# A change to a kernel

A Trainium2 kernel in raw Bass. Each change is traced through the code before it is run; then its result is given, and at the end why.

## The inputs

From the reference program:

~~~python
kernel_name = 'mk_gnn_resnorm_d2_gnn_r8_0cd9f9'
~~~

The reference program's inputs, by name, type and shape:

~~~text
x: float32 [12500, 128]
src: int32 [400000]
dst: int32 [400000]
edge_attr_64: float32 [400000, 64]
edge_weight: float32 [400000]
node_vec: float32 [12500]
L0_gnn_time_w: float32 [32]
L0_gnn_time_b: float32 [32]
L0_gnn_Wq: float32 [128, 128]
L0_gnn_bq: float32 [128]
L0_gnn_Wk: float32 [128, 128]
L0_gnn_bk: float32 [128]
L0_gnn_Wv: float32 [128, 128]
L0_gnn_bv: float32 [128]
L0_gnn_We: float32 [96, 128]
L0_gnn_Wskip: float32 [128, 128]
L0_gnn_bskip: float32 [128]
L1_gnn_W: float32 [128, 128]
L1_gnn_b: float32 [128]
~~~

## The kernel

This version passes the check below. Parts that the changes do not touch are left out, as marked.

~~~python
from contextlib import ExitStack
import numpy as np
import concourse.bass as bass
from concourse import mybir
F32 = mybir.dt.float32
I32 = mybir.dt.int32
BF16 = mybir.dt.bfloat16
ALU = mybir.AluOpType
ACT = mybir.ActivationFunctionType
AX = mybir.AxisListType
P = 128
G = 4
UNROLL = 8
# ... lines 14 to 16 left out
PI = float(np.pi)
TWO_PI_HI = 6.28125
TWO_PI_LO = 2.0 * PI - TWO_PI_HI
PI_BELOW = float(np.nextafter(np.float32(PI), np.float32(0)))
def build(nc, x, src, dst, attr, weight, node_vec, time_w, time_b, Wq, bq, Wk, bk, Wv, bv, We, Wskip, bskip, W1, b1, out):
    N, C = x.shape
    E, MSG = attr.shape
    TD = time_w.shape[0]
    HEADS, CH = 2, C // 2
    KV = 2 * C + 1
    NB = -(-N // P)
# ... lines 28 to 30 left out
    ST = -(-TILES // G)
    LASTBASE = E - G * P
    PADT = ST * G - TILES
    STEPS = -(-(ST + NB - 1) // UNROLL) * UNROLL
    COLS = (STEPS - NB + 1) * G
    NT = TILES // P
    TREST = TILES - NT * P
    HB = CH + 1
    FB = 7
    assert G == 4 and C == P and NB % FB == 0 and E % P == 0 and STEPS % UNROLL == 0 and (NB // FB) % 2 == 0
    ctx = ExitStack()
    with ctx:
        def sb(name, shape, dt=F32):
            return ctx.enter_context(nc.sbuf_tensor(name, shape, dt))
        def sem(name):
            return ctx.enter_context(nc.semaphore(name))
        def sems(name, n):
            return [sem(f"{name}{i}") for i in range(n)]
# ... lines 49 to 51 left out
        h_d = nc.dram_tensor("h_scratch", (NPAD, C), F32).ap()
        CLEAR = -(-(NB + 1) // (STEPS // UNROLL))
        part_d = [nc.dram_tensor(f"part_scratch{g}", (CLEAR * (STEPS // UNROLL) * P, C), F32).ap() for g in range(G)]
        icol_i = sb("icol_i", [P, 1], I32)
        irow = sb("irow", [P, P])
        icol = sb("icol", [P, 1])
        ident = sb("ident", [P, P])
        ones = sb("ones", [P, P])
        zero = sb("zero", [P, 1])
        minus_big = sb("minus_big", [P, 1])
        eps = sb("eps", [P, 1])
        We1 = sb("We1", [TD + MSG, C])
        wrow = sb("wrow", [P, TD])
        brow = sb("brow", [P, TD])
        W1T = sb("W1T", [P, C])
        b1b = sb("b1b", [P, C])
        earlier = sb("earlier", [P, P])
        spare = sb("spare", [P, 1])
        zrow = sb("zrow", [P, C])
        tables = sb("tables", [P, 3, COLS])
# ... lines 72 to 80 stand in the diff
        acc = sb("acc", [P, NB * HEADS * HB])
        KS, QS = 8, 4
        kv = sb("kv", [P, KS, G, KV])
        kv_flat = kv[:, :, :, :].rearrange("p s g c -> p (s g c)")
        idx = sb("idx", [P, KS, G], I32)
        rel_dst = sb("rel_dst", [P, KS, G])
        src_f = sb("src_f", [P, KS, G])
        twins = sb("twins", [P, 2, G])
        wt = sb("wt", [P, KS, G])
        feat = sb("feat", [P, KS, G, TD + MSG])
        feat_flat = feat[:, :, :, :].rearrange("p s g c -> p (s g c)")
        qb = sb("qb", [P, QS, C])
        oh = sb("oh", [P, KS, G, P])
        ohT = sb("ohT", [P, QS, G * P])
        penT = sb("penT", [P, 2, G * P])
# ... lines 96 to 104 stand in the diff
        junk = sb("junk", [P, 2, G * P], BF16)
        m_tile = sb("m_tile", [P, 2, HEADS])
        m_new = sb("m_new", [P, QS, HEADS])
# ... lines 108 to 114 stand in the diff
        f_y, f_out = ([kv_flat[:, KS * G * C + (2 * a + j) * W7:KS * G * C + (2 * a + j + 1) * W7] for j in range(2)] for a in range(2))
        f_part = [[acc[:, (G * j + g) * W7:(G * j + g + 1) * W7] for g in range(G)] for j in range(2)]
        aggT = mix[:, 0:2, :]
        oh_flat = oh[:, :, :, :].rearrange("p s g n -> p (s g n)")
        opening = [0]
        def view(n):
            opening[0] += n
            return oh_flat[:, opening[0] - n:opening[0]]
        istep_i = view(STEPS).bitcast(I32)
        istep = view(STEPS)
        W1n = view(C)
        last_upd = view(P)
        lu_t = view(NB)
        xT = view(2 * P).rearrange("p (k n) -> p k n", k=2)
        stage = view(6 * P).rearrange("p (k a e) -> p k a e", k=2, a=3)
        RAW = (NT + 1) * P
        raw = acc[:, 0:3 * RAW].rearrange("p (a c) -> p a c", a=3)
        raw_i = acc[:, 0:3 * RAW].bitcast(I32).rearrange("p (a c) -> p a c", a=3)
        W, bias = kv_flat[:, 0:4 * C], kv_flat[:, 4 * C:8 * C]
        NODE = 4 * C + 1
# ... lines 135 to 140 left out
        mv = sb("mv", [P, 2, FB, 2])
        std = sb("std", [P, 2, FB])
        rstd = sb("rstd", [P, 2, FB])
        banks = [ctx.enter_context(nc.psum_tensor(f"bank{i}", [P, 512], F32)) for i in range(8)]
        ohT_ps = banks[0]
        featT_ps = banks[1][0:TD + MSG, :]
        e_ps, q_ps = banks[2], banks[3]
        row_ps = [banks[4], banks[5]]
        agg_ps, me_ps = banks[6][:, 0:HEADS * HB], banks[7][:, 0:G * HEADS]
        s_iota, s_const, s_load, s_ident = sem("s_iota"), sem("s_const"), sem("s_load"), sem("s_ident")
        s_const2 = sem("s_const2")
        s_w1t, s_w1c = sem("s_w1t"), sem("s_w1c")
        s_tl = sem("s_tl")
        s_tc, s_tp, s_tw = sem("s_tc"), sem("s_tp"), sem("s_tw")
        s_last, s_cmp, s_walk, s_blk, s_tab = sem("s_last"), sem("s_cmp"), sem("s_walk"), sem("s_blk"), sem("s_tab")
        s_lu, s_lut, s_luc = sem("s_lu"), sem("s_lut"), sem("s_luc")
        s_xin, s_xlast = sems("s_xin", 2), sem("s_xlast")
        s_xt, s_xtc, s_proj, s_node, s_xsk = sem("s_xt"), sem("s_xtc"), sem("s_proj"), sem("s_node"), sem("s_xsk")
        s_nout = sems("s_nout", 2)
        s_idx, s_gather = sem("s_idx"), sems("s_gather", KS)
# ... lines 161 to 167 stand in the diff
        s_clear = sem("s_clear")
        s_fin, s_fout = sems("s_fin", 2), sems("s_fout", 2)
        s_f = sems("s_f", 2)
        s_fsq = sem("s_fsq")
        s_fdone = sem("s_fdone")
        s_zero = sem("s_zero")
        s_take1, s_woh, s_srow, s_same, s_twin, s_idx1 = (sem("s_take1"), sem("s_woh"), sem("s_srow"), sem("s_same"),
                                                          sem("s_twin"), sem("s_idx1"))
        s_h, s_mix, s_mixc, s_sum, s_rows, s_scat = (sems("s_h", QS), sem("s_mix"), sem("s_mixc"), sem("s_sum"),
                                                     sem("s_rows"), sems("s_scat", G))
        s_spare = sem("s_spare")
        s_gin, s_pin, s_gout = sems("s_gin", 2), sems("s_pin", 2), sems("s_gout", 2)
        s_at, s_atc, s_lin, s_lind = sem("s_at"), sem("s_atc"), sem("s_lin"), sem("s_lind")
        s_gb, s_gst, s_gv, s_gsq, s_gr, s_gdone = (sem("s_gb"), sem("s_gst"), sem("s_gv"), sem("s_gsq"), sem("s_gr"), sem("s_gdone"))
        N_LOADS = 13
        F_PARTS = 7
        HALF = (range(0, 4), range(4, FB))
        PIECE = 8
        ANG = 5
        FG = NB // FB
        def wait(eng, s, value):
            if not isinstance(value, int) or value > 0:
                eng.wait_ge(s, value)
        class Step:
# ... lines 192 to 194 left out
            def before(self, n):
                return self.s - n + 1
# ... lines 197 to 200 left out
        LOOPS = STEPS // UNROLL
        def exists(st):
            return not isinstance(st.s, int) or 0 <= st.s < STEPS
        def encodings(st):
            return feat[:, st.k:st.k + BATCH, :, 0:TD].rearrange("p s g c -> p (s g) c")
        def at(i, k, *stages):
            for stage_of, ahead in stages:
                if exists(Step(i, k + ahead)):
                    stage_of(Step(i, k + ahead))
# ... lines 210 to 231 left out
        assert all(min(UNROLL * r + UNROLL - 1, NB - 1) // FB <= 2 * r + 1 for r in range(FG // 2)) and FG // 2 < LOOPS - 1
        def second_layer(eng, close, body):
            close(0, True)
            body(0)
            with eng.Fori(1, FG // 2 - 1) as i:
                close(i, True)
                body(i)
            close(FG // 2 - 1, False)
            body(FG // 2 - 1)
            with eng.Fori(FG // 2, LOOPS - 1) as i:
                body(i)
            body(LOOPS - 1)
        def node_rounds(eng, body):
            body(0)
            with eng.Fori(1, FG // 2 - 1) as i:
                body(i)
            body(FG // 2 - 1)
# ... lines 249 to 254 left out
        def _(sp):
# ... lines 256 to 259 left out
                    sp.dma_start(to[:, lo:hi, :], v[lo * P * P:hi * P * P].rearrange("(j t e) -> t j e", t=P, e=P)).then_inc(s_tl, 16)
                sp.dma_start(to[0:TREST, NT, :], v[NT * P * P:E].rearrange("(t e) -> t e", e=P)).then_inc(s_tl, 16)
            sp.wait_ge(s_const, 1)
            sp.dma_start(last_upd[0:NB - 1, :], node_vec[0:N - TAIL].rearrange("(b n) -> b n", n=P)).then_inc(s_lu, 16)
            sp.dma_start(last_upd[NB - 1:NB, 0:TAIL], node_vec[N - TAIL:N].rearrange("(a n) -> a n", a=1)).then_inc(s_lu, 16)
            for j, (w, b) in enumerate(((Wq, bq), (Wskip, bskip), (Wk, bk), (Wv, bv))):
                sp.dma_start(W[:, j * C:(j + 1) * C], w).then_inc(s_load, 16)
                sp.dma_start(bias[:, j * C:(j + 1) * C], b.rearrange("(a c) -> a c", a=1).to_broadcast([P, C])).then_inc(s_load, 16)
            sp.dma_start(We1[:, :], We).then_inc(s_load, 16)
            for row, v in ((wrow, time_w), (brow, time_b)):
                sp.dma_start(row[:, :], v.rearrange("(a d) -> a d", a=1).to_broadcast([P, TD])).then_inc(s_load, 16)
            sp.dma_start(W1n[:, :], W1).then_inc(s_load, 16)
            sp.dma_start(b1b[:, :], b1.rearrange("(a c) -> a c", a=1).to_broadcast([P, C])).then_inc(s_load, 16)
            def node_load(g, k):
                sp.dma_start(node_x[:, k, :, :], rows_of(x, g)).then_inc(s_xin[k], 16)
            def node_store(g, k):
                sp.wait_ge(s_xsk, g + 1)
                for d, lo, hi in ((q_d, 0, C), (xs_d, C, 2 * C), (kv_d, 2 * C, NODE)):
                    sp.dma_start(rows_of(d, g), node_row[:, k, :, lo:hi]).then_inc(s_nout[k], 16)
            node_load(0, 0)
# ... lines 280 to 295 stand in the diff
            sp.wait_ge(s_proj, NB)
            def step_loads(i):
                for part in part_d:
                    sp.dma_start(part[bass.ds(i * (CLEAR * P), CLEAR * P), :].rearrange("(j p) c -> p j c", p=P),
                                 zrow[:, :].unsqueeze(1).to_broadcast([P, CLEAR, C])).then_inc(s_zero, 16)
                for k in range(UNROLL):
                    st = Step(i, k)
                    row = sp.value_load(row_i[0:1, bass.ds(st.s, 1)], min_val=0, max_val=LASTBASE)
                    blk = sp.value_load(blk_i[0:1, bass.ds(st.s, 1)], min_val=0, max_val=NB - 1)
                    wait(sp, s_feat, st.before(KS))
                    sp.dma_start(feat[:, k, :, TD:TD + MSG], attr[bass.ds(row, G * P), :].rearrange("(g p) c -> p g c", p=P)).then_inc(s_msg[k], 16)
                    wait(sp, s_qg, st.before(QS))
                    sp.dma_start(qb[:, k % QS, :], q_d[bass.ds(blk * P, P), :]).then_inc(s_q[k % QS], 16)
            rounds(sp, step_loads)
            sp.wait_ge(s_acc, STEPS)
            def close0_load(g, k):
                sp.dma_start(as_blocks(f_in[k]), rows_of(xs_d, g)).then_inc(s_fin[k], 16)
            def close0_store(g, k):
                sp.wait_ge(s_fdone, g + 1)
                sp.dma_start(rows_of(h_d, g), as_blocks(f_out[k])).then_inc(s_fout[k], 16)
# ... lines 316 to 324 left out
            def block_loads(i):
                for k in range(UNROLL):
                    st = Step(i, k)
                    blk = sp.value_load(blk_i[0:1, bass.ds(st.s, 1)], min_val=0, max_val=NB - 1)
                    wait(sp, s_sum, st.before(QS))
                    sp.dma_start(qb[:, k % QS, :], h_d[bass.ds(blk * P, P), :]).then_inc(s_h[k % QS], 16)
            second_layer(sp, close0, block_loads)
            for g in range(G):
                sp.wait_ge(s_scat[g], 16 * STEPS)
# ... lines 334 to 340 left out
            with sp.Fori(0, FG // 2 - 1) as i:
# ... lines 342 to 345 left out
            close1_store(FG - 2, 0)
            sp.wait_ge(s_gdone, FG)
            sp.dma_start(out[full:full + (FB - 1) * P, :].rearrange("(j p) c -> p j c", p=P),
                         as_blocks(f_out[1])[:, 0:FB - 1, :]).then_inc(s_gout[1], 16)
            sp.dma_start(out[N - TAIL:N, :], as_blocks(f_out[1])[0:TAIL, FB - 1, :]).then_inc(s_gout[1], 16)
            sp.wait_ge(s_gout[0], 16 * (FG // 2))
            sp.wait_ge(s_gout[1], 16 * (FG // 2) + 16)
        @block.gpsimd
        def _(pool):
            pool.iota(icol_i[:, :], pattern=[[0, 1]], base=0, channel_multiplier=1).then_inc(s_iota, 1)
            pool.iota(istep_i[:, :], pattern=[[1, STEPS]], base=0, channel_multiplier=0).then_inc(s_iota, 1)
            for k in range(2):
                pool.wait_ge(s_nout[k], 48 * (FG // 2))
            pool.wait_ge(s_tab, 1)
            def take_stage(st):
                k = st.k
                col = pool.value_load(col_i[0:1, bass.ds(st.s, 1)], min_val=0, max_val=COLS - G)
                wait(pool, s_oh, st.before(KS))
                wait(pool, s_arg, 1 + 3 * (st.batch() - KS // BATCH))
                pool.tensor_copy(idx[:, k, :], src_t[:, bass.ds(col, G)])
                pool.tensor_copy(wt[:, k, :], wt_t[:, bass.ds(col, G)])
                pool.tensor_tensor(rel_dst[:, k, :], dst_t[:, bass.ds(col, G)], base_of[:, bass.ds(st.s, 1)].to_broadcast([P, G]),
                                   ALU.subtract).then_inc(s_idx, 1)
# ... lines 369 to 375 stand in the diff
                                            bass.IndirectOffsetOnAxis(ap=idx[:, k, g:g + 1], axis=0)).then_inc(s_gather[k], 16)
            def arg_stage(st):
                a, done = encodings(st), 3 * st.batch()
                pool.wait_ge(s_idx, st.s + BATCH)
                for j in range(BATCH):
                    pool.wait_ge(s_gather[st.k + j], 16 * G * st.use(KS))
                pool.tensor_tensor(rel[:, :], kv[:, st.k:st.k + BATCH, :, 2 * C].rearrange("p s g -> p (s g)"),
                                   wt[:, st.k:st.k + BATCH, :].rearrange("p s g -> p (s g)"), ALU.subtract).then_inc(s_arg, 1)
                pool.wait_ge(s_arg, done + 1)
                if not isinstance(st.s, int) or st.s >= KS:
                    pool.wait_ge(s_feat, st.s + BATCH - KS + 1)
                pool.tensor_tensor(a, rel[:, :].unsqueeze(2).to_broadcast([P, BATCH * G, TD]),
                                   wrow[:, :].unsqueeze(1).to_broadcast([P, BATCH * G, TD]), ALU.mult).then_inc(s_arg, 1)
                pool.wait_ge(s_arg, done + 2)
                pool.tensor_tensor(a, a, brow[:, :].unsqueeze(1).to_broadcast([P, BATCH * G, TD]), ALU.add).then_inc(s_arg, 1)
            def gathers(i):
                for k in range(UNROLL):
                    at(i, k, (take_stage, 1), (gather_stage, 0))
                    if k % BATCH == 0:
                        at(i, k, (arg_stage, -BATCH))
# ... lines 396 to 399 left out
            def scatters(i):
                for k in range(UNROLL):
# ... lines 402 to 404 left out
                    for g in range(G):
                        wait(pool, s_scat[g], 16 * st.s)
                        pool.nop(nofuse=True)
                        pool.indirect_dma_start(part_d[g], bass.IndirectOffsetOnAxis(ap=idx[:, k, g:g + 1], axis=0),
                                                sum_ring[:, k, g, :], None, compute_op=ALU.add).then_inc(s_scat[g], 16)
            rounds(pool, scatters)
        @block.tensor
        def _(pe):
# ... lines 413 to 425 left out
            pe.matmul(banks[0][:, 0:half], ident[:, P - 1:P].to_broadcast([P, P]), last_col[:, 0:half], start=True, stop=True).then_inc(s_last, 1)
            pe.matmul(banks[1][:, 0:ST - 1 - half], ident[:, P - 1:P].to_broadcast([P, P]), last_col[:, half:ST - 1], start=True, stop=True).then_inc(s_last, 1)
            pe.wait_ge(s_walk, 1)
            for j in range(2):
                w = STEPS // 2
# ... lines 431 to 434 left out
            def turned(i, n):
                b, k = 2 * FB * i + n, n // FB
                if n % FB == 0:
                    if isinstance(i, int) and 2 * i + k == FG - 1:
# ... lines 439 to 443 left out
            def project(i):
                for n in range(2 * FB):
# ... lines 446 to 448 left out
                    elif not isinstance(i, int) or i < FG // 2 - 1:
                        turned(i + 1, 0)
                    pe.wait_ge(s_xtc, b + 1)
                    wait(pe, s_node, b - 1)
                    pe.matmul(banks[6 + n % 2][:, :], xT[:, n % 2, :], W[:, :], start=True, stop=True).then_inc(s_proj, 1)
            turned(0, 0)
            node_rounds(pe, project)
            def me_stage(st):
                k, r = st.k, st.k % QS
                pe.wait_ge(s_mnew, st.s + 1)
                wait(pe, s_shift, st.s)
                for g in range(G):
                    op = pe.matmul(me_ps[:, g * HEADS:(g + 1) * HEADS], ohT[:, r, g * P:(g + 1) * P], m_new[:, r, :], start=True, stop=True)
                op.then_inc(s_me, 1)
            def feat_stage(st):
                pe.wait_ge(s_msg[st.k], 16 * st.use(KS))
                pe.wait_ge(s_enc, st.batch() + 1)
                wait(pe, s_featc, st.s)
                for g in range(G):
                    op = pe.transpose(featT_ps[:, g * P:(g + 1) * P], feat[:, st.k, g, :], ident[:, :])
# ... lines 469 to 475 stand in the diff
            def q_stage(st):
                r = st.k % QS
                pe.wait_ge(s_q[r], 16 * st.use(QS))
                pe.wait_ge(s_ohtc, st.s + 1)
                wait(pe, s_alpha, st.s)
                for g in range(G):
                    op = pe.matmul(q_ps[:, g * P:(g + 1) * P], ohT[:, r, g * P:(g + 1) * P], qb[:, r, :], start=True, stop=True)
                op.then_inc(s_qg, 1)
            def sum_stage(st):
                k, r = st.k, st.k % QS
                pe.wait_ge(s_wv, st.s + 1)
                wait(pe, s_acc, st.s)
                for g in range(G):
                    op = pe.matmul(agg_ps, oh[:, k, g, :], wv[:, k % 2, g, :, :].rearrange("p h c -> p (h c)"),
                                   start=(g == 0), stop=(g == G - 1))
                op.then_inc(s_agg, 1)
            def row_stage(st):
                r = st.k % QS
                pe.wait_ge(s_alpha, st.s + 1)
                for h in range(HEADS):
                    wait(pe, s_mx, HEADS * (st.s - 1) + h + 1)
                    for g in range(G):
                        op = pe.transpose(row_ps[h][:, g * P:(g + 1) * P], alpha[:, r, g, h:h + 1].to_broadcast([P, P]), ident[:, :])
# ... lines 499 to 505 left out
            def body(i):
                for k in range(UNROLL):
                    at(i, k, (feat_stage, 5), (me_stage, 2), (oht_stage, 6), (e_stage, 5), (q_stage, 5), (row_stage, 4), (sum_stage, 1))
            pipeline(pe, body)
            def row1_stage(st):
                pe.wait_ge(s_take1, st.s + 1)
                wait(pe, s_same, st.s)
                for g in range(G):
                    op = pe.transpose(banks[0][:, g * P:(g + 1) * P], src_f[:, st.k, g:g + 1].to_broadcast([P, P]), ident[:, :])
# ... lines 515 to 523 left out
            def sum1_stage(st):
# ... lines 525 to 527 left out
                wait(pe, s_rows, st.before(2))
                for g in range(G):
                    op = pe.matmul(banks[2 + st.k % 2][:, g * P:(g + 1) * P], mix[:, r, g * P:(g + 1) * P], qb[:, r, :], start=True, stop=True)
# ... lines 531 to 552 left out
            def close1(i):
                for n in range(4):
# ... lines 555 to 557 left out
                    elif not isinstance(i, int) or i < FG // 2 - 1:
# ... lines 559 to 567 left out
        def _(act):
            act.wait_ge(s_clear, 1)
            def table_round(j, k, n):
                act.wait_ge(s_tp, j + 1)
                pieces = [(0, n - G + PADT, 0), (n - G + PADT, n, PADT)] if n < P and PADT else [(0, n, 0)]
                for lo, hi, shift in pieces:
                    op = act.activation(tables[:, :, bass.ds(j * P + lo + shift, hi - lo)],
                                        banks[k][:, 0:3 * P].rearrange("p (a t) -> p a t", a=3)[:, :, lo:hi], ACT.Copy)
                op.then_inc(s_tw, 1)
            table_rounds(act, table_round)
            act.wait_ge(s_lut, 1)
            act.activation(lu_t, banks[2][:, 0:NB], ACT.Copy).then_inc(s_luc, 1)
            act.wait_ge(s_w1t, 1)
            act.activation(W1T[:, :], banks[5][:, 0:C], ACT.Copy).then_inc(s_w1c, 1)
            def turned(i):
                for n in range(2 * FB):
                    b = 2 * FB * i + n
                    act.wait_ge(s_xt, b + 1)
                    wait(act, s_proj, b - 1)
                    act.activation(xT[:, n % 2, :], banks[n % 2][:, 0:P], ACT.Copy).then_inc(s_xtc, 1)
            node_rounds(act, turned)
            def keep_stage(st):
                act.wait_ge(s_drop, st.s + 1)
                wait(act, s_acc, st.before(QS))
                act.activation(keep[:, st.k % QS, :], m_drop[:, st.k % QS, :], ACT.Exp, bias=zero[:, :]).then_inc(s_keep, 1)
            def exp_stage(st):
                k = st.k % 2
                act.wait_ge(s_shift, st.s + 1)
                wait(act, s_agg, st.before(2))
# ... lines 597 to 606 stand in the diff
                act.wait_ge(s_feat, st.s + 1)
                wait(act, s_e, st.before(2))
                act.activation(featT[:, st.k % 2, :], featT_ps, ACT.Copy).then_inc(s_featc, 1)
            def sine_stage(st):
                act.wait_ge(s_ang, ANG * (st.batch() + 1))
                enc = encodings(st)
                act.activation(enc, enc, ACT.Sin, bias=zero[:, :]).then_inc(s_enc, 1)
            def ohtc_stage(st):
                r = st.k % QS
                act.wait_ge(s_oht, st.s + 1)
                wait(act, s_me, st.before(QS))
                act.activation(ohT[:, r, :], ohT_ps[:, :], ACT.Copy).then_inc(s_ohtc, 1)
            def pen_stage(st):
                act.wait_ge(s_ohtc, st.s + 1)
                wait(act, s_mx, HEADS * st.before(2))
                act.activation(penT[:, st.k % 2, :], ohT[:, st.k % QS, :], ACT.Identity, scale=BIG, bias=minus_big[:, :]).then_inc(s_pen, 1)
            def body(i):
                for k in range(UNROLL):
                    sines = [(sine_stage, 6)] if k % BATCH == 2 else []
                    at(i, k, (featc_stage, 5), (weigh_stage, 1), (keep_stage, 2), *sines, (exp_stage, 2), (ohtc_stage, 6), (pen_stage, 4))
# ... lines 627 to 635 left out
            def mix_stage(st):
                r = st.k % QS
                act.wait_ge(s_mix, st.s + 1)
                wait(act, s_sum, st.before(QS))
                act.activation(mix[:, r, :], banks[1][:, :], ACT.Copy).then_inc(s_mixc, 1)
            def rows_out(st):
                act.wait_ge(s_sum, st.s + 1)
                for g in range(G):
                    wait(act, s_scat[g], 16 * st.before(KS))
                act.activation(sum_ring[:, st.k, :, :].rearrange("p g c -> p (g c)"), banks[2 + st.k % 2][:, :], ACT.Copy).then_inc(s_rows, 1)
            def body1(i):
                for k in range(UNROLL):
                    at(i, k, (mix_stage, 1), (rows_out, 0))
            mix_stage(Step(0, 0))
            second_layer(act, close0, body1)
            def load_parts(g, k):
                for part, to in zip(part_d, f_part[k]):
                    act.dma_start(as_blocks(to), rows_of(part, g)).then_inc(s_pin[k], 16)
# ... lines 654 to 656 left out
            def close1(i):
                for k in range(2):
                    g = 2 * i + k
                    for h in range(2):
# ... lines 661 to 663 left out
                        act.activation(aggT[:, h, 0:n], banks[2 + h][:, 0:n], ACT.Copy).then_inc(s_atc, 1)
                    if not isinstance(i, int) or i < FG // 2 - 1:
# ... lines 666 to 668 left out
            for g in range(G):
                act.wait_ge(s_scat[g], 16 * STEPS)
# ... lines 671 to 673 left out
            root1(FG - 1, 1)
        @block.vector
        def _(dve):
# ... lines 677 to 685 left out
            dve.memset(dst_t[:, (ST - 1) * G:COLS], float(4 * NPAD)).then_inc(s_clear, 1)
# ... lines 687 to 689 left out
            dve.tensor_copy(istep[:, :], istep_i[:, :]).then_inc(s_const, 1)
            dve.wait_ge(s_const, 2)
            dve.tensor_scalar(spare[:, :], icol[:, :], float(NPAD), None, ALU.add)
# ... lines 693 to 697 left out
                dve.tensor_copy(stage[0:n, k, 0:2, :], raw_i[0:n, 0:2, bass.ds(j * P, P)])
                dve.tensor_copy(stage[0:n, k, 2, :], raw[0:n, 2, bass.ds(j * P, P)]).then_inc(s_tc, 1)
            dve.wait_ge(s_tl, 16 * 3 * (-(-NT // PIECE) + 1))
            table_rounds(dve, table_round)
            dve.wait_ge(s_tw, NT + 1)
            dve.tensor_scalar(thr[:, :], icol[:, :], float(P), float(P), ALU.mult, ALU.add).then_inc(s_cmp, 1)
            dve.wait_ge(s_cmp, 1)
            dve.wait_ge(s_last, 2)
            half = (ST - 1 + 1) // 2
            dve.tensor_scalar(late_row[:, 0:half], banks[0][:, 0:half], thr[:, 0:1], None, ALU.is_lt)
            dve.tensor_scalar(late_row[:, half:ST - 1], banks[1][:, 0:ST - 1 - half], thr[:, 0:1], None, ALU.is_lt).then_inc(s_cmp, 1)
            dve.wait_ge(s_cmp, 2)
            dve.tensor_reduce(before[:, :], late_row[:, 0:ST - 1], AX.X, ALU.add).then_inc(s_cmp, 1)
            dve.wait_ge(s_cmp, 3)
            dve.tensor_tensor(at_step[:, :], before[:, :], icol[:, :], ALU.add).then_inc(s_cmp, 1)
            dve.wait_ge(s_cmp, 4)
            dve.tensor_scalar(late_row[:, 0:STEPS], istep[:, :], at_step[:, 0:1], None, ALU.is_gt).then_inc(s_walk, 1)
            dve.wait_ge(s_blk, 2)
            w = STEPS // 2
            for j in range(2):
# ... lines 718 to 728 stand in the diff
            dve.tensor_scalar(fresh[:, 1:STEPS], fresh[:, 1:STEPS], -BIG, None, ALU.mult)
            dve.tensor_scalar(base_of[:, :], base_of[:, :], float(P), None, ALU.mult).then_inc(s_tab, 1)
            dve.wait_ge(s_tab, 1)
            dve.wait_ge(s_load, 16 * N_LOADS)
            dve.tensor_scalar(W[:, 0:C], W[:, 0:C], CH ** -0.5, None, ALU.mult)
            dve.tensor_scalar(bias[:, 0:C], bias[:, 0:C], CH ** -0.5, None, ALU.mult)
            dve.tensor_scalar(brow[:, :], brow[:, :], PI / 2, None, ALU.add).then_inc(s_const2, 1)
            dve.wait_ge(s_const2, 1)
            dve.wait_ge(s_luc, 1)
            def nodes(i):
                for k in range(2):
                    g = 2 * i + k
                    if not isinstance(i, int) or i:
                        dve.wait_ge(s_nout[k], 48 * i)
                        dve.nop(nofuse=True)
                    dve.tensor_copy(node_row[:, k, :, 4 * C], lu_t[:, bass.ds(g * FB, FB)])
                    for j in range(FB):
                        dve.wait_ge(s_proj, g * FB + j + 1)
                        dve.tensor_tensor(node_row[:, k, j, 0:4 * C], banks[6 + (k * FB + j) % 2][:, :], bias, ALU.add).then_inc(s_node, 1)
                    dve.wait_ge(s_node, (g + 1) * FB)
                    xs = node_row[:, k, :, C:2 * C]
                    dve.tensor_tensor(xs, xs, node_x[:, k, :, :], ALU.add).then_inc(s_xsk, 1)
            node_rounds(dve, nodes)
            dve.memset(acc[:, :], 0.0)
            def onehot_stage(st):
                dve.wait_ge(s_idx, st.s + 1)
                wait(dve, s_agg, st.before(KS))
                dve.tensor_tensor(oh[:, st.k, :, :], irow[:, :].unsqueeze(1).to_broadcast([P, G, P]),
                                  rel_dst[:, st.k, :].unsqueeze(2).to_broadcast([P, G, P]), ALU.is_equal).then_inc(s_oh, 1)
            def angle(n):
                def stage_of(st):
                    a, t = encodings(st), turns[:, :, :]
                    done = ANG * st.batch()
                    if n:
                        dve.wait_ge(s_ang, done + n)
                    else:
                        dve.wait_ge(s_arg, 3 * (st.batch() + 1))
                    if n == 0:
                        op = dve.tensor_scalar(t, a, 0.5 / PI, MAGIC, ALU.mult, ALU.add)
                    elif n == 1:
                        op = dve.tensor_scalar(t, t, MAGIC, None, ALU.subtract)
                    elif n == 2:
                        op = dve.scalar_tensor_tensor(out=a, in0=t, scalar=-TWO_PI_HI, in1=a, op0=ALU.mult, op1=ALU.add)
                    elif n == 3:
                        op = dve.scalar_tensor_tensor(out=a, in0=t, scalar=-TWO_PI_LO, in1=a, op0=ALU.mult, op1=ALU.add)
                    else:
# ... lines 775 to 797 stand in the diff
                def stage_of(st):
                    dve.wait_ge(s_pen, st.s + 1)
                    wait(dve, s_mnew, st.before(2))
                    dve.wait_ge(s_row, HEADS * st.s + h + 1)
                    wait(dve, s_mx, HEADS * (st.s - 1) + h + 1)
                    dve.nop(nofuse=True)
                    dve.tensor_tensor_reduce(junk[:, h, :], row_ps[h][:, :], penT[:, st.k % 2, :], 1.0, -BIG, ALU.add, ALU.max,
                                             m_tile[:, st.k % 2, h:h + 1]).then_inc(s_mx, 1)
                return stage_of
            def running_stage(st):
                r, last, new = st.k % QS, (st.k - 1) % QS, fresh[:, bass.ds(st.s, 1)]
                dve.wait_ge(s_mx, HEADS * (st.s + 1))
                wait(dve, s_mnew, st.s)
                wait(dve, s_me, st.before(QS))
                dve.scalar_tensor_tensor(out=m_new[:, r, :], in0=m_new[:, last, :], scalar=new, in1=m_tile[:, st.k % 2, :],
                                         op0=ALU.add, op1=ALU.max).then_inc(s_mnew, 1)
            def drop_stage(st):
                r, last, new = st.k % QS, (st.k - 1) % QS, fresh[:, bass.ds(st.s, 1)]
                dve.wait_ge(s_mnew, st.s + 1)
                wait(dve, s_keep, st.before(QS))
                dve.scalar_tensor_tensor(out=m_drop[:, r, :], in0=m_new[:, last, :], scalar=new, in1=m_new[:, r, :],
                                         op0=ALU.add, op1=ALU.subtract).then_inc(s_drop, 1)
            def shift_stage(st):
                k = st.k % 2
                dve.wait_ge(s_me, st.s + 1)
                wait(dve, s_ex, st.before(2))
                dve.tensor_tensor(shifted[:, k, :, :], alpha[:, st.k % QS, :, :], me_ps.rearrange("p (g h) -> p g h", h=HEADS), ALU.subtract).then_inc(s_shift, 1)
            def sum_stage(st):
                k = st.k
                blk = blocks[k]
                dve.wait_ge(s_agg, st.s + 1)
                dve.wait_ge(s_keep, st.s + 1)
                wait(dve, s_acc, st.s)
                for h in range(HEADS):
                    here = acc[:, bass.ds(blk * (HEADS * HB) + h * HB, HB)]
                    op = dve.scalar_tensor_tensor(out=here, in0=here, scalar=keep[:, st.k % QS, h:h + 1], in1=agg_ps[:, h * HB:(h + 1) * HB],
                                                  op0=ALU.mult, op1=ALU.add)
                op.then_inc(s_acc, 1)
            blocks = {}
            def block_stage(st):
                blocks[st.k] = dve.value_load(blk_i[0:1, bass.ds(st.s, 1)], min_val=0, max_val=NB - 1)
            def body(i):
# ... lines 840 to 847 stand in the diff
                for k in range(2):
                    dve.tensor_scalar(den[:, k, :], sums_of(2 * i + k)[:, :, CH], 1e-16, None, ALU.add).then_inc(s_f[k], 1)
                for k in range(2):
                    dve.wait_ge(s_f[k], F_PARTS * i + 1)
                    dve.reciprocal(rden[:, k, :], den[:, k, :]).then_inc(s_f[k], 1)
                for k in range(2):
                    dve.wait_ge(s_f[k], F_PARTS * i + 2)
                    dve.tensor_tensor(f_y[k].rearrange("p (j c) -> p j c", c=CH), sums_of(2 * i + k)[:, :, 0:CH],
                                      rden[:, k, :].unsqueeze(2).to_broadcast([P, FB * HEADS, CH]), ALU.mult).then_inc(s_f[k], 1)
                for k in range(2):
                    dve.wait_ge(s_f[k], F_PARTS * i + 3)
                    dve.wait_ge(s_fin[k], 16 * i + 16)
                    dve.tensor_tensor(f_y[k], f_y[k], f_in[k], ALU.add).then_inc(s_f[k], 1)
                for k in range(2):
                    dve.wait_ge(s_f[k], F_PARTS * i + 4)
                    for j in range(FB):
                        op = dve.bn_stats(stats[:, k, j, :], as_blocks(f_y[k])[:, j, :])
                    op.then_inc(s_f[k], 1)
                for k in range(2):
                    dve.wait_ge(s_f[k], F_PARTS * i + 5)
# ... lines 868 to 874 left out
                for k in range(2):
# ... lines 876 to 878 left out
                    for j in range(FB):
                        op = dve.tensor_scalar(as_blocks(f_out[k])[:, j, :], as_blocks(f_y[k])[:, j, :], mv[:, k, j, 0:1], rstd[:, k, j:j + 1],
                                               ALU.subtract, ALU.mult)
# ... lines 882 to 884 left out
            def take1(st):
                k = st.k
                col = cols[(k - LEAD) % UNROLL]
                wait(dve, s_idx1, st.before(KS))
                wait(dve, s_srow, st.before(KS))
                dve.tensor_scalar(rel_dst[:, k, :], dst_t[:, bass.ds(col, G)], base_of[:, bass.ds(st.s, 1)], None, ALU.subtract)
                dve.tensor_copy(wt[:, k, :], wt_t[:, bass.ds(col, G)])
                dve.tensor_copy(src_f[:, k, :], src_t[:, bass.ds(col, G)]).then_inc(s_take1, 1)
            def weight_stage(st):
                k, r = st.k, st.k % QS
                dve.wait_ge(s_take1, st.s + 1)
                wait(dve, s_mix, st.before(QS))
                for g in range(G):
                    op = dve.tensor_scalar(oh[:, r, g, :], irow[:, :], rel_dst[:, k, g:g + 1], wt[:, k, g:g + 1], ALU.is_equal, ALU.mult)
                op.then_inc(s_woh, 1)
            def same_stage(st):
                k, r = st.k, st.k % QS
                dve.wait_ge(s_srow, st.s + 1)
                wait(dve, s_mix, st.before(QS))
                dve.tensor_tensor(same[:, r, :, :], banks[0][:, :].rearrange("p (g e) -> p g e", e=P),
                                  src_f[:, k, :].unsqueeze(2).to_broadcast([P, G, P]), ALU.is_equal).then_inc(s_same, 1)
            def twin_stage(st):
                k, r, j = st.k, st.k % QS, st.k % 2
                dve.wait_ge(s_same, st.s + 1)
                wait(dve, s_idx1, st.before(2))
                dve.nop(nofuse=True)
                for g in range(G):
                    op = dve.tensor_tensor_reduce(junk[:, j, g * P:(g + 1) * P], same[:, r, g, :], earlier[:, :], 1.0, 0.0, ALU.mult, ALU.add,
                                                  twins[:, j, g:g + 1])
                op.then_inc(s_twin, 1)
            def spare_stage(st):
                j = st.k % 2
                dve.wait_ge(s_twin, st.s + 1)
                dve.tensor_scalar(twins[:, j, :], twins[:, j, :], 0.0, spare[:, 0:1], ALU.is_gt, ALU.mult).then_inc(s_spare, 1)
            def place_stage(st):
                k = st.k
                dve.wait_ge(s_spare, st.s + 1)
                for g in range(G):
                    wait(dve, s_scat[g], 16 * st.before(KS))
# ... lines 924 to 926 left out
            def table_columns(first, n):
                _, found = nc.values_load_multi_w_load_instructions(
                    col_i[0:1, bass.ds(first, n)], engines=(mybir.EngineType.DVE,), min_val=0, max_val=COLS - G)
                cols[:] = list(found)
            def body1(i):
                table_columns(UNROLL * i + LEAD, min(UNROLL, STEPS - UNROLL * i - LEAD) if isinstance(i, int) else UNROLL)
                for k in range(UNROLL):
                    at(i, k, (same_stage, 1), (spare_stage, 0), (weight_stage, 1), (place_stage, 0), (twin_stage, 1), (take1, LEAD))
# ... lines 935 to 942 left out
            def products(g, i, k):
                yb, xin = as_blocks(f_y[k]), as_blocks(f_in[k])
                dve.wait_ge(s_gin[k], 16 * (i + 1))
                dve.tensor_tensor(xin, xin, b1b[:, :].unsqueeze(1).to_broadcast([P, FB, C]), ALU.add).then_inc(s_gb, 1)
                dve.wait_ge(s_gb, g + 1)
                for h in range(2):
                    j, n = HALF[h][0], len(HALF[h])
                    dve.wait_ge(s_lin, 2 * g + h + 1)
                    dve.tensor_tensor(yb[:, j:j + n, :], xin[:, j:j + n, :], as_blocks(banks[4 + h][:, 0:n * C]), ALU.add).then_inc(s_lind, 1)
# ... lines 952 to 960 left out
            def normalize(g, i, k):
# ... lines 962 to 966 left out
                for j in range(FB):
                    op = dve.tensor_scalar(as_blocks(f_out[k])[:, j, :], as_blocks(f_y[k])[:, j, :], mv[:, k, j, 0:1], rstd[:, k, j:j + 1],
                                           ALU.subtract, ALU.mult)
# ... lines 970 to 978 left out
            with dve.Fori(2, FG // 2) as i:
                close1(i)
            normalize(FG - 1, FG // 2 - 1, 1)
# ... lines 982 to 998 left out
~~~

## The check

Each version is built for the chip and then run in the instruction-level simulator with its race detector on. The run must end, and the outputs must be finite and agree with the reference within bounds. A version can fail by a data race, a semaphore race, a deadlock, NaN or inf, wrong values, a read of memory that it has not written, or a refusal by the build. The simulator fills memory that was never written with NaN and refuses most reads of bytes that still belong to an earlier tile. The race detector takes semaphore waits and drains, with what follows from them, as order. Queue order serves between TensorE's matmuls and transposes, except in the row-tile case below; on another engine it does not order a compute instruction's write after an earlier compute instruction's read, whatever the distance. It also counts as data races, when nothing orders them, two engines on one PSUM bank and 32-partition quadrant, reads included; two matmuls from different row tiles of one tiling mode into one bank and quadrant; and two Pool instructions in which different Q7 cores both read or both write the same 16 partitions, the cores being counted from each operand's start partition. A wait on an engine's compute instruction covers its earlier compute instructions. Most reads of SBUF or PSUM bytes last written under another tensor's name are refused, padding included.

## Change 1, to the kernel above

~~~diff
--- before.py
+++ after.py
@@ -72,9 +72,8 @@
         src_t, dst_t, wt_t = (tables[:, a, :] for a in range(3))
         base_of = sb("base_of", [P, STEPS])
         fresh = sb("fresh", [P, STEPS])
-        col_i = sb("col_i", [1, STEPS], I32)
-        row_i = sb("row_i", [1, STEPS], I32)
-        blk_i = sb("blk_i", [1, STEPS], I32)
+        walk_i = sb("walk_i", [65, STEPS], I32)
+        col_i, row_i, blk_i = (walk_i[p:p + 1, :] for p in (0, 32, 64))
         thr = sb("thr", [P, 1])
         before = sb("before", [P, 1])
         at_step = sb("at_step", [P, 1])
@@ -96,9 +95,8 @@
         featT = sb("featT", [TD + MSG, 2, G * P])
         rel = sb("rel", [P, BATCH * G])
         turns = sb("turns", [P, BATCH * G, TD])
-        ke = sb("ke", [P, G, C])
+        kve = sb("kve", [P, QS, G, 2 * C])
         prod = sb("prod", [P, G * C], BF16)
-        ve = sb("ve", [P, QS, G, C])
         wv = sb("wv", [P, 2, G, HEADS, HB])
         alpha = sb("alpha", [P, QS, G, HEADS])
         shifted = sb("shifted", [P, 2, G, HEADS])
@@ -108,7 +106,7 @@
         m_drop = sb("m_drop", [P, QS, HEADS])
         keep = sb("keep", [P, QS, HEADS])
         same = ohT[:, :, :].rearrange("p s (g e) -> p s g e", e=P)
-        mix = ve[:, :, :, :].rearrange("p s g c -> p s (g c)")
+        mix = kve[:, :, :, :].rearrange("p s g c -> p (s g c)")[:, 0:QS * G * P].rearrange("p (s c) -> p s c", s=QS)
         sum_ring = kv_flat[:, 0:KS * G * C].rearrange("p (s g c) -> p s g c", s=KS, g=G)
         W7 = FB * C
         f_in = [feat_flat[:, j * W7:(j + 1) * W7] for j in range(2)]
@@ -161,7 +159,7 @@
         s_msg, s_q = sems("s_msg", KS), sems("s_q", QS)
         s_oh, s_oht, s_ohtc, s_pen = sem("s_oh"), sem("s_oht"), sem("s_ohtc"), sem("s_pen")
         s_arg, s_ang, s_enc, s_feat, s_featc = sem("s_arg"), sem("s_ang"), sem("s_enc"), sem("s_feat"), sem("s_featc")
-        s_e, s_qg, s_ke, s_alpha, s_ve = sem("s_e"), sem("s_qg"), sem("s_ke"), sem("s_alpha"), sem("s_ve")
+        s_e, s_qg, s_alpha, s_kve = sem("s_e"), sem("s_qg"), sem("s_alpha"), sem("s_kve")
         s_row, s_mx, s_mnew, s_drop = sem("s_row"), sem("s_mx"), sem("s_mnew"), sem("s_drop")
         s_me, s_shift, s_keep, s_ex, s_wv, s_agg, s_acc = (sem("s_me"), sem("s_shift"), sem("s_keep"), sem("s_ex"),
                                                             sem("s_wv"), sem("s_agg"), sem("s_acc"))
@@ -280,16 +278,18 @@
             node_load(1, 1)
             with sp.Fori(0, FG // 2 - 2) as i:
                 for k in range(2):
+                    sp.wait_ge(s_xsk, 2 * i + k + 1)
+                    node_load(2 * i + k + 2, k)
                     node_store(2 * i + k, k)
-                    node_load(2 * i + k + 2, k)
+            sp.wait_ge(s_xsk, FG - 3)
+            node_load(FG - 2, 0)
             node_store(FG - 4, 0)
-            node_load(FG - 2, 0)
-            node_store(FG - 3, 1)
+            sp.wait_ge(s_xsk, FG - 2)
             full = (FG - 1) * FB * P
             sp.dma_start(node_x[:, 1, 0:FB - 1, :], x[full:N - TAIL, :].rearrange("(j p) c -> p j c", p=P)).then_inc(s_xlast, 16)
             sp.dma_start(node_x[0:TAIL, 1, FB - 1, :], x[N - TAIL:N, :]).then_inc(s_xlast, 16)
-            for k in range(2):
-                node_store(FG - 2 + k, k)
+            for g in range(FG - 3, FG):
+                node_store(g, g % 2)
             for k in range(2):
                 sp.wait_ge(s_nout[k], 48 * (FG // 2))
             sp.wait_ge(s_tab, 1)
@@ -369,7 +369,7 @@
             def gather_stage(st):
                 k = st.k
                 pool.wait_ge(s_idx, st.s + 1)
-                wait(pool, s_ve, st.before(KS))
+                wait(pool, s_kve, st.before(KS))
                 pool.nop(nofuse=True)
                 for g in range(G):
                     pool.indirect_dma_start(kv[:, k, g, :], None, kv_d,
@@ -469,7 +469,7 @@
                 op.then_inc(s_feat, 1)
             def e_stage(st):
                 pe.wait_ge(s_featc, st.s + 1)
-                wait(pe, s_ve, st.s)
+                wait(pe, s_kve, st.s)
                 for g in range(G):
                     op = pe.matmul(e_ps[:, g * P:(g + 1) * P], featT[:, st.k % 2, g * P:(g + 1) * P], We1[:, :], start=True, stop=True)
                 op.then_inc(s_e, 1)
@@ -597,10 +597,10 @@
                 act.activation(wv[:, k, :, :, CH], shifted[:, k, :, :], ACT.Exp, bias=zero[:, :]).then_inc(s_ex, 1)
             def weigh_stage(st):
                 act.wait_ge(s_ex, st.s + 1)
-                act.wait_ge(s_ve, st.s + 1)
+                act.wait_ge(s_kve, st.s + 1)
                 for g in range(G):
                     for h in range(HEADS):
-                        op = act.activation(wv[:, st.k % 2, g, h, 0:CH], ve[:, st.k % QS, g, h * CH:(h + 1) * CH], ACT.Copy,
+                        op = act.activation(wv[:, st.k % 2, g, h, 0:CH], kve[:, st.k % QS, g, C + h * CH:C + (h + 1) * CH], ACT.Copy,
                                             scale=wv[:, st.k % 2, g, h, CH:HB])
                 op.then_inc(s_wv, 1)
             def featc_stage(st):
@@ -718,11 +718,11 @@
                 op = dve.tensor_copy(base_of[:, j * w:(j + 1) * w], banks[3 + j][:, 0:w])
             op.then_inc(s_cmp, 1)
             dve.wait_ge(s_cmp, 5)
-            dve.tensor_copy(blk_i[:, :], base_of[0:1, :])
+            dve.tensor_copy(blk_i, base_of[64:65, :])
             dve.tensor_tensor(istep[:, :], istep[:, :], base_of[:, :], ALU.subtract).then_inc(s_cmp, 1)
             dve.wait_ge(s_cmp, 6)
-            dve.tensor_scalar(col_i[:, :], istep[0:1, :], float(G), None, ALU.mult)
-            dve.tensor_scalar(row_i[:, :], istep[0:1, :], float(G * P), float(LASTBASE), ALU.mult, ALU.min)
+            dve.tensor_scalar(col_i, istep[0:1, :], float(G), None, ALU.mult)
+            dve.tensor_scalar(row_i, istep[32:33, :], float(G * P), float(LASTBASE), ALU.mult, ALU.min)
             dve.memset(fresh[:, 0:1], -BIG)
             dve.tensor_tensor(fresh[:, 1:STEPS], base_of[:, 1:STEPS], base_of[:, 0:STEPS - 1], ALU.subtract).then_inc(s_cmp, 1)
             dve.wait_ge(s_cmp, 7)
@@ -775,23 +775,22 @@
                         op = dve.tensor_scalar(a, a, -PI_BELOW, PI_BELOW, ALU.max, ALU.min)
                     op.then_inc(s_ang, 1)
                 return stage_of
-            def key_stage(st):
+            def kve_stage(st):
+                wait(dve, s_wv, st.before(QS))
                 dve.wait_ge(s_e, st.s + 1)
-                wait(dve, s_alpha, st.s)
-                dve.tensor_tensor(ke[:, :, :], kv[:, st.k, :, 0:C], e_ps[:, :].rearrange("p (g c) -> p g c", c=C), ALU.add).then_inc(s_ke, 1)
-            def value_stage(st):
-                wait(dve, s_wv, st.before(QS))
-                dve.tensor_tensor(ve[:, st.k % QS, :, :], kv[:, st.k, :, C:2 * C], e_ps[:, :].rearrange("p (g c) -> p g c", c=C), ALU.add).then_inc(s_ve, 1)
+                dve.tensor_tensor(kve[:, st.k % QS, :, :].rearrange("p g (a c) -> p g a c", a=2),
+                                  kv[:, st.k, :, 0:2 * C].rearrange("p g (a c) -> p g a c", a=2),
+                                  e_ps[:, :].rearrange("p (g c) -> p g c", c=C).unsqueeze(2).to_broadcast([P, G, 2, C]), ALU.add).then_inc(s_kve, 1)
             def alpha_stage(st):
                 wait(dve, s_shift, st.before(QS))
                 dve.wait_ge(s_qg, st.s + 1)
-                dve.wait_ge(s_ke, st.s + 1)
+                dve.wait_ge(s_kve, st.s + 1)
                 wait(dve, s_alpha, st.s)
                 dve.nop(nofuse=True)
                 for g in range(G):
                     for h in range(HEADS):
                         c = slice(g * C + h * CH, g * C + (h + 1) * CH)
-                        op = dve.tensor_tensor_reduce(prod[:, c], ke[:, g, h * CH:(h + 1) * CH], q_ps[:, c], 1.0, 0.0, ALU.mult, ALU.add,
+                        op = dve.tensor_tensor_reduce(prod[:, c], kve[:, st.k % QS, g, h * CH:(h + 1) * CH], q_ps[:, c], 1.0, 0.0, ALU.mult, ALU.add,
                                                       alpha[:, st.k % QS, g, h:h + 1])
                 op.then_inc(s_alpha, 1)
             def maximum(h):
@@ -840,8 +839,8 @@
                 for k in range(UNROLL):
                     begin = [(angle(0), 7)] if k % BATCH == 1 else []
                     part = [[(angle(n), 6)] if k % BATCH == 2 else [] for n in range(ANG)]
-                    at(i, k, (key_stage, 4), *part[1], (value_stage, 4), *part[2], (block_stage, 0), (onehot_stage, 7), *part[3],
-                       (alpha_stage, 4), *part[4], (maximum(0), 3), (maximum(1), 3), (sum_stage, 0), (running_stage, 3), (shift_stage, 2), *begin, (drop_stage, 3))
+                    at(i, k, (kve_stage, 4), *part[1], (block_stage, 0), (onehot_stage, 7), *part[2], (alpha_stage, 4), *part[3],
+                       *part[4], (maximum(0), 3), (maximum(1), 3), (sum_stage, 0), (running_stage, 3), (shift_stage, 2), *begin, (drop_stage, 3))
             pipeline(dve, body)
             dve.wait_ge(s_acc, STEPS)
             def close0(i, more):
~~~

### Trace

1. The hunks, in order.
   - `col_i`, `row_i`, `blk_i` become rows 0, 32 and 64 of one `walk_i` [65, STEPS].
   - `ke` [P, G, C] and `ve` [P, QS, G, C] become `kve` [P, 4, 4, 256].
   - `mix` becomes a view of `kve`, built by a rearrange, a slice and a second rearrange.
   - `s_ke` and `s_ve` become `s_kve`.
   - SP's node loop issues loads ahead of stores, with explicit `s_xsk` waits.
   - `gather_stage`, `e_stage` and `weigh_stage` wait on `s_kve`; `weigh_stage` reads columns C and up.
   - DVE fills the walk rows from partitions 0, 32 and 64.
   - `kve_stage` replaces two stages, and `alpha_stage` reads `kve`.
   - DVE's stage order in `body` changes.

2. Walk rows. `dve.tensor_copy(blk_i, base_of[64:65, :])` reads and writes partition 64. `row_i` takes `istep[32:33, :]` into partition 32, and `col_i` stays on 0. Is the data the same on each partition? `istep_i` has `channel_multiplier=0`, and `base_of` is copied for all partitions from the banks and later used as the block base on all of them. The subtraction covers `istep[:, :]` whole. Later readers use `row_i[0:1, bass.ds(st.s, 1)]`, which is relative to a one-row view. The writes precede `s_tab`, for which SP waits before its loads. Start partitions 0, 32 and 64 are quadrant starts. This place is closed by those lines.

3. Node loads. For g = 0, SP waits for `s_xsk` 1, then loads group 2 into slot 0. The last DVE reader of `node_x` slot 0 is the add that increments `s_xsk`; PE's transposes of those blocks precede the `s_proj` values on which DVE's `s_node` rests, so they are covered as well. The loop's last trip, i = FG//2 - 3, handles groups FG-6 and FG-5 and loads FG-4 and FG-3. After it, `s_xsk` FG-3 releases group FG-4's slot for load FG-2, and `s_xsk` FG-2 releases slot 1 for the last partial load. Stores FG-3, FG-2 and FG-1 follow. Can DVE starve? Its group FG-1 needs `s_nout[1]` at 48*(FG//2 - 1), which store FG-3 completes. SP issues that store after waiting only for `s_xsk` FG-2. No cycle, and the number of stores is unchanged.

4. `kve_stage` operands. The output of one slot is [128, 4, 2, 128], with g step 256. The kv input is [128, 4, 2, 128], with g step 257 and a step 128. The `e_ps` input is [128, 4, 1, 128] broadcast to [128, 4, 2, 128]. Each has three free dimensions. One tensor input is PSUM and one SBUF, as the Trainium skill's PSUM page allows for VectorE. Output column c < 128 is key + e, and columns 128..255 are value + e. `weigh_stage` reads `C + h * CH`, hence 128..191 and 192..255; `alpha_stage` reads 0..63 and 64..127. These indices agree.

5. Ring order. At s = 0 to 3 the `s_wv` wait has value at most 0 and is skipped. At s = 4, `wait(dve, s_wv, 1)` covers the value read of step 0. Does it cover the key read by `alpha_stage` of step 0 as well? Weigh 0 waits for `s_ex`, that for `s_shift`, that for `s_me`, that for `s_mnew`, that for `s_mx`, and the maxima need `s_row`, whose PE stage waits for `s_alpha` 1. The chain closes it, and for s = 12 it is the same with weigh 8. The RAW side has `dve.wait_ge(s_kve, st.s + 1)`.

6. The other users. `e_stage` of s waits for `s_kve` s, so the single read of bank 2 at s-1 has finished. `gather_stage` of step 8 waits for `s_kve` 1, covering both halves of kv slot 0. At trip position k, `kve_stage` of k+4 needs weigh k, which ACT issued at position k-1 (`weigh_stage`, 1). PE's `e_stage` of k+5 needs kve k+4 from the same position, which needs nothing later. At the last steps `exists` trims both. No deadlock appears.

7. Angles. `angle(2)` moves after `onehot_stage`, and 3 and 4 become adjacent. Each still waits for `s_ang` at `done + n`, so results 0 to 4 remain chained.

8. The `mix` view, taken literally: `kve[:, :, :, :].rearrange("p s g c -> p s (g c)")[:, 0:QS * G * P].rearrange("p (s c) -> p s c", s=QS)`. After the first rearrange, what is the shape? The pattern keeps `s` outside the parentheses, so it is three-dimensional: [128, 4, 1024]. The slice `[:, 0:2048]` therefore applies to the axis `s`, whose size is 4, not to a flat axis of 4096 elements. 2048 is beyond 4.

9. Could the slice be clamped and the result still serve? A clamped slice leaves [128, 4, 1024], three axes. The following pattern `"p (s c) -> p s c"` names an input of two axes, `p` and `(s c)`. Three axes cannot match two. `kv_flat` uses `"p s g c -> p (s g c)"`, which does flatten; here the flattening is missing. A surviving trailing axis would also break the consumers: `mix[:, r, g * P:(g + 1) * P]` and the ACT copy of `banks[1][:, :]` need 512 per slot in three axes.

10. When is this line run? It stands in `build`, before any engine block, directly after `same`, unconditionally. So it is evaluated on every build, before an instruction of the pipelined body exists. Neither a slot's order nor a value matters by then.

11. Space. `kve` is 16384 bytes against 2048 + 8192, a growth of 6144, less 8 * STEPS bytes from the walk rows. The full total cannot be formed, since lines such as 135 to 140 are left out.

12. Weighing. The walk rows, the node loop, the merged add and its semaphores all close. The view for `mix` fails on every schedule, since it slices an axis of 4 by 2048 and then regroups three axes with a two-axis pattern. The forecast is that construction of the kernel stops with an error there, so the build refuses it.

Verdict before the run: the build refuses it (chance of passing: 5 in 100).

### Result

The version passed the check.

## Why change 1 passed

A near version was refused by the build:

~~~text
AssertionError: activation free size mismatch: AP[0] has 1024 elements per partition, AP[1] has 512 elements per partition
  line 995, in kernel: build(nc, *args, out)
  line 567, in build: @block.scalar
  line 649, in _: mix_stage(Step(0, 0))
  line 640, in mix_stage: act.activation(mix[:, r, :], banks[1][:, :], ACT.Copy).then_inc(s_mixc, 1)
~~~

From that version to this one:

~~~diff
--- before.py
+++ after.py
@@ -107,5 +107,5 @@
         keep = sb("keep", [P, QS, HEADS])
         same = ohT[:, :, :].rearrange("p s (g e) -> p s g e", e=P)
-        mix = kve[:, :, :, :].rearrange("p s g c -> p s (g c)")
+        mix = kve[:, :, :, :].rearrange("p s g c -> p (s g c)")[:, 0:QS * G * P].rearrange("p (s c) -> p s c", s=QS)
         sum_ring = kv_flat[:, 0:KS * G * C].rearrange("p (s g c) -> p s g c", s=KS, g=G)
         W7 = FB * C
~~~

The riskiest place is the reuse of `kve` as `mix` in the second layer. Merging `ke` and `ve` into `kve = sb("kve", [P, QS, G, 2 * C])` makes each slot G * 2C = 4 * 256 = 1024 elements, while a `mix` slot must stay at 512, the width of `banks[1][:, :]`. The near version kept `"p s g c -> p s (g c)"`, so `mix[:, r, :]` had 1024 elements against 512, which are the two numbers in the message at `mix_stage(Step(0, 0))`. The rule is the builder's, from the message: an activation's input and output must have equal free sizes.

The passing line flattens with `"p s g c -> p (s g c)"` to 4096 elements per partition, keeps `0:QS * G * P` = 2048, and splits them by `s=QS` into 4 slots of 512. That is a legal cut of a two-axis view. `aggT` takes two of those slots.

The merged first-layer slots also hold. `kve_stage` waits with `wait(dve, s_wv, st.before(QS))` before overwriting a slot, and `alpha_stage` waits for `s_kve`. The key read of the old slot is covered because weighing follows `s_ex`, `s_shift`, `s_me`, `s_mnew`, `s_mx` and the row stage's wait on `s_alpha`.

On a chip. No chip run of this version is shown, and a pass in the simulator leaves that open.

The trace in hindsight. Step 8 went wrong. It claims to take the line literally, but quotes `rearrange("p s g c -> p s (g c)")`, the pattern of the removed line. The added line in the diff has `rearrange("p s g c -> p (s g c)")`. The view is therefore [128, 4096], not [128, 4, 1024], and the slice `0:2048` lies inside its second axis. Copying the added line exactly and multiplying 4 * 4 * 256 would have shown this before the run.

Step 9 builds on the misquotation: flattening is not missing, and `"p (s c) -> p s c"` receives two axes. Step 10 is right that the line always runs in `build`, but no error follows from it. Step 12 repeats the false fault, which the passing version does not have.

Step 2 infers equal rows of `base_of` from its use on all partitions; its producing matmuls are not all printed, so that inference is weaker than stated. The counts in steps 3, 4, 5, 6 and 11 stand on recount.

To carry over. When a buffer that another phase reuses through a view is widened, copy the new view expression exactly and compute its shape after each rearrange and slice, then compare the slot size with every operand it is paired with.
